# A change to a kernel

A Trainium2 kernel in raw Bass. Each change is traced through the code before it is run; then its result is given, and at the end why.

## The inputs

The reference program's inputs, by name, type and shape:

~~~text
x: float32 [2, 128, 256]
ctx_1024: float32 [2, 2048, 128]
mask_BxS2_bf1: bool [2, 2048]
L0_xattn_Wq: float32 [256, 2048]
L0_xattn_Wk: float32 [128, 1024]
L0_xattn_Wv: float32 [128, 1024]
L0_xattn_Wo: float32 [2048, 256]
L0_attn_in_proj_w: float32 [1288, 256]
L0_attn_conv_w: float32 [768, 1, 4]
L0_attn_conv_b: float32 [768]
L0_attn_A_log: float32 [8]
L0_attn_D: float32 [8]
L0_attn_dt_bias: float32 [8]
L0_attn_norm_w: float32 [512]
L0_attn_out_proj_w: float32 [256, 512]
L0_ffn_gate_w: float32 [16, 256]
L0_ffn_w1: float32 [16, 256, 176]
L0_ffn_w2: float32 [16, 176, 256]
L0_ffn_sw1: float32 [1, 256, 176]
L0_ffn_sw2: float32 [1, 176, 256]
~~~

## The kernel

This version passes the check below. Parts that the changes do not touch are left out, as marked.

~~~python
from contextlib import ExitStack
import concourse.bass as bass
from concourse import mybir
ALU = mybir.AluOpType
ACT = mybir.ActivationFunctionType
AX_X = mybir.AxisListType.X
F32 = mybir.dt.float32
F32R = mybir.dt.float32r
BF16 = mybir.dt.bfloat16
U8 = mybir.dt.uint8
P = 128
B = 2
D = 256
KT = D // P
S = 2048
ST = S // P
BANK = 512
NB = S // BANK
NKV = 8
SCALE = float(P) ** -0.5
MASKED = -1e30
DI = 512
NH = 8
HD = DI // NH
C = P // 2
NX = 6
NI = 2 * DI + 2 * P + NH
CW = 4
WARM_START, WARM_SSM, WARM_CONV, WARM_EXPERTS = 20, 32, 20, 24
E = 16
H = 176
NM = 24
G = 4
TPB = 4
LAG = 2
NPK = NM + LAG
PART = 32
W3 = 3 * PART
N_VEC = 2
EPS = 1e-5
def cross_attention_ssm_moe(nc, x, ctx, ctx_t, mask, wqk, wvo, win_t, small_by_row, small_by_head, wout_t, w_packs,
                            expert_rows, out):
    with ExitStack() as stack:
        def sem(name):
            return stack.enter_context(nc.semaphore(name))
        def psum(name, shape):
            return stack.enter_context(nc.psum_tensor(name, shape, F32))
        def sbuf_in(scope):
            return lambda name, shape, dt=F32: scope.enter_context(nc.sbuf_tensor(name, shape, dt))
        sc_ps = psum("sc_ps", [P, NB, BANK])
        tr_ps = psum("tr_ps", [P, 2, BANK])
        pv_ps = psum("pv_ps", [P, BANK])
        misc_ps = psum("misc_ps", [P, BANK])
        keep = sbuf_in(stack)
        x_sb = keep("x_sb", [P, B, D])
        ident = keep("ident", [P, P])
        after = keep("after", [P, P])
        after_in = keep("after_in", [P, P])
        upto = keep("upto", [P, P])
        upto_c = keep("upto_c", [P, C])
        win = keep("win", [P, KT, NI])
        by_row = keep("by_row", [P, NX * CW + NX + DI // P + KT * E])
        by_head = keep("by_head", [P, 3, NH])
        a_rate = keep("a_rate", [P, NH])
        any_valid = keep("any_valid", [P, B])
        stats = keep("stats", [P, B, 6])
# ... lines 67 to 114 left out
        l_sb = sbuf_in(late)
        x1 = l_sb("x1", [P, B, D])
        xn2 = l_sb("xn2", [P, B, D])
        x2T = l_sb("x2T", [P, KT, B * P])
        wout = l_sb("wout", [P, DI // P, D])
        conv = l_sb("conv", [P, NX, B, P])
        xc = l_sb("xc", [P, NX, B, P])
        dtv = l_sb("dtv", [P, 14, B, NH])
        dt = l_sb("dt", [P, B, NH])
        a_dt = l_sb("a_dt", [P, B, NH])
# ... lines 125 to 127 left out
        bc = l_sb("bc", [P, B, P])
        bc_in = l_sb("bc_in", [P, B, P])
        mT = l_sb("mT", [P, B, NH, P])
        xdt = l_sb("xdt", [P, B, NH, HD])
        xd = l_sb("xd", [P, B, NH, HD])
        xq = l_sb("xq", [P, B, 2, NH, HD])
        y_off = l_sb("y_off", [P, B, NH, HD])
        y_add = l_sb("y_add", [P, B, NH, HD])
        sz = l_sb("sz", [P, B, DI])
        y1 = l_sb("y1", [P, B, DI])
        y2 = l_sb("y2", [P, B, DI])
# ... lines 139 to 143 left out
        x2 = l_sb("x2", [P, B, D])
        xn3 = l_sb("xn3", [P, B, D])
# ... lines 146 to 152 left out
        pairs = l_sb("pairs", [P, B * G, 6])
        gsum = l_sb("gsum", [P, B, G])
        low_g = l_sb("low_g", [P, G, G])
        low_e = l_sb("low_e", [P, E, E])
        cmp_g = l_sb("cmp_g", [P, 3, B, G, G])
        rank_g = l_sb("rank_g", [P, B, G])
        sel_g = l_sb("sel_g", [P, B, G])
        cand = l_sb("cand", [P, B, E])
        cmp_e = l_sb("cmp_e", [P, 3, B, E, E])
        rank_e = l_sb("rank_e", [P, B, E])
        sel_e = l_sb("sel_e", [P, B, E])
        wsel = l_sb("wsel", [P, B, E])
        wsum = l_sb("wsum", [P, B])
# ... lines 166 to 176 left out
        hc_lo = l_sb("hc_lo", [P, 4, B * P], F32R)
        res = l_sb("res", [P, B, D])
        late.close()
        cut = [0, NX * CW, NX * CW + NX, NX * CW + NX + DI // P, NX * CW + NX + DI // P + KT * E]
        convw = by_row[:, cut[0]:cut[1]].rearrange("p (j w) -> p j w", w=CW)
        convb, normw = by_row[:, cut[1]:cut[2]], by_row[:, cut[2]:cut[3]]
        gate = by_row[:, cut[3]:cut[4]].rearrange("p (k e) -> p k e", e=E)
        alog, dskip, dtb = (by_head[:, k] for k in range(3))
        x_in, mask_in, vec_in, rows_in = sem("x_in"), sem("mask_in"), sem("vec_in"), sem("rows_in")
        ctxT_in = [sem(f"ctxT_in{b}") for b in range(B)]
        ctx_in = [sem(f"ctx_in{b}") for b in range(B)]
# ... lines 188 to 190 left out
        const_set, const_ok, split_hi, split_lo = sem("const_set"), sem("const_ok"), sem("split_hi"), sem("split_lo")
# ... lines 192 to 203 left out
        dt_ps, dt_abs, dt_exp, dt_one, dt_ln, a_ok = sem("dt_ps"), sem("dt_abs"), sem("dt_exp"), sem("dt_one"), sem("dt_ln"), sem("a_ok")
        xbc_ps, tap0, taps, xc_ok, z_ps, sz_ok = sem("xbc_ps"), sem("tap0"), sem("taps"), sem("xc_ok"), sem("z_ps"), sem("sz_ok")
        steps0_ok, steps1_ok, seg_ps, decay_ok = sem("steps0_ok"), sem("steps1_ok"), sem("seg_ps"), sem("decay_ok")
        ends_ps, ends_ok, xq_ok, off_ps = sem("ends_ps"), sem("ends_ok"), sem("xq_ok"), sem("off_ps")
        g_ps, bc_ok, bcin_ok, xh_ps, xdt_ok, mT_ok = sem("g_ps"), sem("bc_ok"), sem("bcin_ok"), sem("xh_ps"), sem("xdt_ok"), sem("mT_ok")
        ssm_ps, y2_ok, sq_ok, ss_ok, rinv_ok = sem("ssm_ps"), sem("y2_ok"), sem("sq_ok"), sem("ss_ok"), sem("rinv_ok")
        yT_ps, yT_ok, o_ps, x2_ok = sem("yT_ps"), sem("yT_ok"), sem("o_ps"), sem("x2_ok")
        dve_step = sem("dve_step")
        order_set, order_ok = sem("order_set"), sem("order_ok")
        gate_ps, sg_ok, comb_ok, combT_ps, combT_ok = sem("gate_ps"), sem("sg_ok"), sem("comb_ok"), sem("combT_ps"), sem("combT_ok")
        x3hi_ok, x3_ok, packhi_ok, pack_ok = sem("x3hi_ok"), sem("x3_ok"), sem("packhi_ok"), sem("pack_ok")
        h_ps, c_ps, h_act, hc_ok, hchi_ok, h_ok = sem("h_ps"), sem("c_ps"), sem("h_act"), sem("hc_ok"), sem("hchi_ok"), sem("h_ok")
# ... lines 216 to 243 left out
            def refill(r, k):
                sp.wait_ge(pack_ok, TPB * r + (k + 1 - TPB))
                sp.dma_start(packs[:, k], w_packs[TPB * r + k]).then_inc(packs_in[k], 16)
# ... lines 247 to 256 left out
        def _(pool):
# ... lines 258 to 268 left out
            def split_wqk(i):
                pool.wait_ge(wqk_in, 16 * i + 16)
                pool.wait_ge(qk_ps, i)
                pool.tensor_tensor(wqk_hi[:], wqk_sb[:], zero[:].broadcast_to(list(wqk_sb.shape)), ALU.add).then_inc(wqk_high, 1)
                pool.wait_ge(wqk_high, i + 1)
                pool.tensor_tensor(wqk_lo[:], wqk_sb[:], wqk_hi[:].bitcast(F32), ALU.subtract).then_inc(wqk_split, 1)
            def split_wvo(i, first):
                pool.wait_ge(wvo_in, 16 * i + 16)
                if not first:
                    pool.wait_ge(fold_ps, i)
                pool.tensor_tensor(wvo_hi[:], wvo_sb[:], zero[:].broadcast_to(list(wvo_sb.shape)), ALU.add).then_inc(wvo_high, 1)
                pool.wait_ge(wvo_high, i + 1)
                pool.tensor_tensor(wvo_lo[:], wvo_sb[:], wvo_hi[:].bitcast(F32), ALU.subtract).then_inc(wvo_split, 1)
# ... lines 282 to 303 left out
            def low_fold(i):
                pool.wait_ge(foldraw_ok, i)
                pool.tensor_tensor(fold_lo[:], fold_raw[:], fold_hi[:].bitcast(F32), ALU.subtract).then_inc(fold_ok, 1)
            def add_y(p, pp):
                pool.wait_ge(y_read, p + 2)
                for h in range(2):
                    pool.wait_ge(y_ok, 2 * p + h + 1)
                    pool.tensor_tensor(yacc[:, pp], yacc[:, pp], y_new[:, h], ALU.add).then_inc(y_ok, 1)
# ... lines 312 to 322 left out
            pool.wait_ge(var_ok, 2)
            pool.tensor_tensor(rstd[:], vare[:], mhalf[:], ALU.pow).then_inc(rstd_ok, 1)
            pool.memset(low_g[:], 1.0).then_inc(order_set, 1)
            pool.memset(low_e[:], 1.0).then_inc(order_set, 1)
            pool.memset(comb3[:], 0.0).then_inc(order_set, 1)
            pool.wait_ge(a_ok, 1)
            pool.tensor_tensor(steps[:, 1], a_dt[:, 1].unsqueeze(2).broadcast_to([P, NH, C]),
                               upto_c[:].unsqueeze(1).broadcast_to([P, NH, C]), ALU.mult).then_inc(steps1_ok, 1)
            pool.wait_ge(order_set, 3)
            pool.memset(comb3[:, :, E], 1.0).then_inc(order_ok, 1)
            pool.affine_select(out=low_g[:], in_=low_g[:], compare_op=ALU.is_gt, fill=0.0, base=0,
                               pattern=[[1, G], [-1, G]], channel_multiplier=0).then_inc(order_ok, 1)
            pool.affine_select(out=low_e[:], in_=low_e[:], compare_op=ALU.is_gt, fill=0.0, base=0,
                               pattern=[[1, E], [-1, E]], channel_multiplier=0).then_inc(order_ok, 1)
            pool.wait_ge(vec_in, 16 * N_VEC)
            pool.wait_ge(wout_in, 16)
            for j in range(DI // P):
                pool.tensor_scalar(wout[:, j], wout[:, j], normw[:, j:j + 1], 1.0, ALU.mult, ALU.mult).then_inc(wout_ok, 1)
            pool.wait_ge(ends_ok, 1)
            for b in range(B):
                pool.wait_ge(xdt_ok, b + 1)
                for c in range(2):
                    rows_c = slice(0, (c + 1) * C)
# ... lines 346 to 348 left out
            def low_pack(p, k):
                pool.wait_ge(packhi_ok, p + 1)
                pool.tensor_tensor(packs_lo[:, k], packs[:, k], packs_hi[:, k].bitcast(F32), ALU.subtract).then_inc(pack_ok, 1)
# ... lines 352 to 362 left out
        def pair_of(u):
            return u // 2
        @block.tensor
        def _(pe):
            def turn_tokens(src, done):
                for k in range(KT):
                    for b in range(B):
                        last = nc.tensor.transpose(tr_ps[:, 0, (k * B + b) * P:(k * B + b + 1) * P],
                                                   src[:, b, k * P:(k + 1) * P], ident[:])
                last.then_inc(done, 1)
            def split_products(dst, w_hi, w_lo, x_hi, x_lo, begins, ends):
                nc.tensor.matmul(dst, w_hi, x_hi, start=begins, stop=False)
                nc.tensor.matmul(dst, w_hi, x_lo, start=False, stop=False)
                return nc.tensor.matmul(dst, w_lo, x_hi, start=False, stop=ends)
            def project_q():
                for h in range(2):
                    for k in range(KT):
                        w, ts = slice(k * 2 * P + h * P, k * 2 * P + (h + 1) * P), slice(k * B * P, (k + 1) * B * P)
                        last = split_products(misc_ps[:, h * B * P:(h + 1) * B * P], wqk_hi[:, w], wqk_lo[:, w],
                                              xnT_hi[:, ts], xnT_lo[:, ts], k == 0, k == KT - 1)
                last.then_inc(q_ps, 1)
            def fold_k():
                split_products(misc_ps[:], wqk_hi[:, KT * 2 * P:], wqk_lo[:, KT * 2 * P:], qT_hi[:], qT_lo[:],
                               True, True).then_inc(qk_ps, 1)
            def fold_v():
                split_products(misc_ps[:], wvo_hi[:, 0:P], wvo_lo[:, 0:P], wvo_hi[:, P:], wvo_lo[:, P:],
                               True, True).then_inc(fold_ps, 1)
            def unit_scores(n, b, h, first):
                cols = slice(h * B * P + b * P, h * B * P + (b + 1) * P)
                for j in range(NB):
                    if not first:
                        pe.wait_ge(masked, 4 * n + (j - 3))
                    js = slice(j * BANK, (j + 1) * BANK)
                    nc.tensor.matmul(sc_ps[:, j], qk_hi[:, cols], ctxT_hi[b][:, js], start=True, stop=False)
                    nc.tensor.matmul(sc_ps[:, j], qk_hi[:, cols], ctxT_lo[b][:, js], start=False, stop=False)
                    nc.tensor.matmul(sc_ps[:, j], qk_lo[:, cols], ctxT_hi[b][:, js],
                                     start=False, stop=True).then_inc(scores, 1)
# ... lines 400 to 409 left out
            def pair_pv(pp, t):
                nc.tensor.matmul(pv_ps[:], ctx_hi[pp][:, t], pt[pp][:, t], start=(t == 0), stop=False)
                last = nc.tensor.matmul(pv_ps[:, 0:2 * P], ctx_lo[pp][:, t], pt[pp][:, t, 0:2 * P],
                                        start=False, stop=(t == ST - 1))
                if t == ST - 1:
                    last.then_inc(pv, 1)
            def pair_y():
                for h in range(2):
                    ts, ds = slice(h * P, (h + 1) * P), slice(h * D, (h + 1) * D)
                    last = split_products(misc_ps[:, ds], outT_hi[:, ts], outT_lo[:, ts], fold_hi[:, ds], fold_lo[:, ds],
                                          True, True)
                last.then_inc(y_ps, 1)
# ... lines 422 to 475 left out
            def keep_clock(bank, turns):
                for n in range(turns):
                    nc.tensor.transpose(bank[:, 0:P], ident[:], ident[:])
# ... lines 479 to 526 left out
                                                win[:, k, DI + j * P:DI + (j + 1) * P], x2T[:, k],
                                                start=(k == 0), stop=(k == KT - 1))
                last.then_inc(xbc_ps, 1)
            for b in range(B):
                for k in range(KT):
                    last = nc.tensor.matmul(sc_ps[:, 3] if b == 0 else pv_ps[:], x2T[:, k, b * P:(b + 1) * P],
                                            win[:, k, 0:DI], start=(k == 0), stop=(k == KT - 1))
                last.then_inc(z_ps, 1)
                if b == 0:
                    pe.wait_ge(const_ok, 8)
                    pe.wait_ge(a_ok, 1)
                    for k, tri in enumerate((after, after_in, upto)):
                        last = nc.tensor.matmul(tr_ps[:, 1, k * B * NH:(k + 1) * B * NH], tri[:],
                                                a_dt[:].rearrange("p b h -> p (b h)"), start=True, stop=True)
                    last.then_inc(ends_ps, 1)
                    pe.wait_ge(steps0_ok, 1)
                else:
                    pe.wait_ge(steps1_ok, 1)
                    pe.wait_ge(ends_ok, 1)
                nc.tensor.matmul(tr_ps[:, b], after_in[:], steps[:, b].rearrange("p h t -> p (h t)"),
                                 start=True, stop=True).then_inc(seg_ps, 1)
            pe.wait_ge(dt_abs, 1)
            keep_clock(misc_ps, WARM_CONV)
            pe.wait_ge(xc_ok, 1)
            for b in range(B):
                last = nc.tensor.matmul(misc_ps[:, b * P:(b + 1) * P], xc[:, 4, b], xc[:, 5, b], start=True, stop=True)
            last.then_inc(g_ps, 1)
            pe.wait_ge(xc_ok, 3)
            for b in range(B):
                for j in range(4):
                    last = nc.tensor.transpose(sc_ps[:, b, j * P:(j + 1) * P], xc[:, j, b], ident[:])
                last.then_inc(xh_ps, 1)
            for b in range(B):
                pe.wait_ge(bc_ok, 1)
                pe.wait_ge(sz_ok, b + 1)
                for c in range(2):
                    pe.wait_ge(xq_ok, 2 * b + c + 1)
                    rows_c = slice(0, (c + 1) * C)
                    last = nc.tensor.matmul((sc_ps[:, 3] if b == 0 else pv_ps[:])[c * C:(c + 1) * C],
                                            bc[rows_c, b, c * C:(c + 1) * C],
                                            xq[rows_c, b, c].rearrange("p h d -> p (h d)"), start=True, stop=True)
                last.then_inc(off_ps, 1)
                pe.wait_ge(mT_ok, b + 1)
                for h in range(NH):
                    last = nc.tensor.matmul((sc_ps[:, 2] if b == 0 else misc_ps[:])[:, h * HD:(h + 1) * HD], mT[:, b, h], xdt[:, b, h],
                                            start=True, stop=True)
                last.then_inc(ssm_ps, 1)
            for b in range(B):
                pe.wait_ge(y2_ok, b + 1)
                if b == 0:
# ... lines 577 to 579 left out
                last.then_inc(yT_ps, 1)
            pe.wait_ge(wout_ok, DI // P)
            for b in range(B):
                pe.wait_ge(yT_ok, b + 1)
# ... lines 584 to 596 left out
            def hidden(m, k):
                pe.wait_ge(pack_ok, m + 1)
                for kt in range(KT):
                    w = slice(kt * P, (kt + 1) * P)
                    last = split_products(sc_ps[:, k, 0:B * P], packs_hi[:, k, w], packs_lo[:, k, w],
                                          x3T_hi[:, kt], x3T_lo[:, kt], kt == 0, kt == KT - 1)
                last.then_inc(h_ps, 1)
# ... lines 604 to 613 left out
            def expert_out(m, k, begins, ends):
                pe.wait_ge(h_ok, m - 1)
                for b in range(B):
                    ts, ks = slice(b * P, (b + 1) * P), (k - LAG) % TPB
                    last = split_products((pv_ps if b == 0 else misc_ps)[:, 0:D], hc_hi[:, ks, ts], hc_lo[:, ks, ts],
                                          packs_hi[:, k, KT * P:], packs_lo[:, k, KT * P:], begins, ends)
                last.then_inc(h_used, 1)
            pe.wait_ge(x2_ok, B)
            pe.wait_ge(x3_ok, 1)
            for k in range(TPB):
                hidden(k, k)
            pe.wait_ge(comb_ok, 1)
            for b in range(B):
                last = nc.tensor.transpose(misc_ps[0:W3, b * P:(b + 1) * P], comb3[:, b], ident[:])
            last.then_inc(combT_ps, 1)
# ... lines 629 to 639 left out
        def _(act):
            def split_high(dst, src, arrived):
                act.wait_ge(arrived, 16)
                nc.scalar.copy(dst, src).then_inc(split_hi, 1)
# ... lines 644 to 679 left out
            def divide_y(p, pp):
                act.wait_ge(y_ps, p + 1)
                act.wait_ge(recips, p + 1)
                act.wait_ge(y_ok, 2 * p + 1)
                for h in range(2):
                    last = nc.scalar.activation(y_new[:, h], misc_ps[:, h * D:(h + 1) * D], ACT.Copy, scale=rz[:, pp, h:h + 1])
                last.then_inc(y_read, 1)
            def high_outT(p):
                act.wait_ge(pv_read, p + 1)
                nc.scalar.copy(outT_hi[:], outT[:]).then_inc(outThi_ok, 1)
            def high_parts(m, mu):
                for g in range(4):
                    act.wait_ge(turned, 4 * m + (g + 1))
                    nc.scalar.copy(pt[mu // 2][:, 4 * g:4 * g + 4, (mu % 2) * P:(mu % 2 + 1) * P],
                                   tr_ps[:, g % 2].rearrange("p (s t) -> p s t", s=4)).then_inc(turned_hi, 1)
            def exponentials(n, u):
                act.wait_ge(negmax, n + 1)
                nc.scalar.activation(probs[:, u % 2], probs[:, u % 2], ACT.Exp, bias=nmax[:, u % 2:u % 2 + 1], scale=1.0,
                                     accum_out=zsum[:, u:u + 1]).then_inc(exps, 1)
# ... lines 699 to 719 left out
            act.wait_ge(vec_in, 16 * N_VEC)
            nc.scalar.activation(a_rate[:], alog, ACT.Exp).then_inc(ahead_exp, 1)
            act.wait_ge(xnT_ps, 2)
            nc.scalar.copy(x2T[:].rearrange("p k t -> p (k t)"), tr_ps[:, 0]).then_inc(xnT_ok, 1)
            act.wait_ge(dt_abs, 1)
            nc.scalar.activation(dtv[:, 4], dtv[:, 3], ACT.Exp).then_inc(dt_exp, 1)
            def first_tap(order, c):
                act.wait_ge(xbc_ps, order + 1)
                for j in (2 * c, 2 * c + 1):
                    last = nc.scalar.activation(conv[:, j], sc_ps[:, c].rearrange("p (j b t) -> p j b t", j=2, b=B)[:, j % 2],
                                                ACT.Identity, bias=convb[:, j:j + 1], scale=convw[:, j, CW - 1:CW])
                last.then_inc(tap0, 1)
            first_tap(0, 2)
            act.wait_ge(dt_one, 1)
            nc.scalar.activation(dtv[:, 8], dtv[:, 5], ACT.Ln).then_inc(dt_ln, 1)
            first_tap(1, 0)
            first_tap(2, 1)
            act.wait_ge(ends_ps, 1)
            nc.scalar.activation(ends[:].rearrange("p k b h -> p (k b h)"), tr_ps[:, 1, 0:3 * B * NH], ACT.Exp).then_inc(ends_ok, 1)
            for b in range(B):
                act.wait_ge(seg_ps, b + 1)
                nc.scalar.activation(decay[:, b].rearrange("p h t -> p (h t)"), tr_ps[:, b], ACT.Exp).then_inc(decay_ok, 1)
            for order, c in enumerate((2, 0, 1)):
                act.wait_ge(taps, 6 * (order + 1))
                nc.scalar.activation(xc[:, 2 * c:2 * c + 2], conv[:, 2 * c:2 * c + 2], ACT.Silu).then_inc(xc_ok, 1)
            for b in range(B):
                act.wait_ge(z_ps, b + 1)
                nc.scalar.activation(sz[:, b], sc_ps[:, 3] if b == 0 else pv_ps[:], ACT.Silu).then_inc(sz_ok, 1)
            def high_pack(p, r, k):
                act.wait_ge(packs_in[k], 16 * r + 16)
                nc.scalar.copy(packs_hi[:, k], packs[:, k]).then_inc(packhi_ok, 1)
            for k in range(TPB):
                high_pack(k, 0, k)
            for b in range(B):
                act.wait_ge(y2_ok, b + 1)
                nc.scalar.activation(ysq[:, b], y2[:, b], ACT.Square, accum_out=ss[:, b:b + 1]).then_inc(sq_ok, 1)
                act.wait_ge(yT_ps, b + 1)
                nc.scalar.copy(yT[:, b].rearrange("p j t -> p (j t)"), tr_ps[:, b]).then_inc(yT_ok, 1)
            act.wait_ge(xnT_ps, 3)
            nc.scalar.copy(x3T[:].rearrange("p k t -> p (k t)"), tr_ps[:, 0]).then_inc(xnT_ok, 1)
            nc.scalar.copy(x3T_hi[:].rearrange("p k t -> p (k t)"), tr_ps[:, 0]).then_inc(x3hi_ok, 1)
            act.wait_ge(gate_ps, 1)
            nc.scalar.activation(sg[:].rearrange("p b e -> p (b e)"), pv_ps[:, 0:B * E], ACT.Sigmoid).then_inc(sg_ok, 1)
            def expert_act(m, k, first):
                act.wait_ge(h_ps, m + 1)
                if not first:
                    act.wait_ge(hc_ok, m - 3)
                nc.scalar.activation(hs[:, k], sc_ps[:, k, 0:B * P], ACT.Silu).then_inc(h_act, 1)
            for k in range(TPB):
                expert_act(k, k, True)
# ... lines 770 to 775 left out
            def expert_step(r, k, more):
                m = TPB * r + k
                expert_act(m, k, False)
                if more:
                    act.wait_ge(h_used, m - 2)
                    high_pack(m + 3, r if k == 0 else r + 1, (k + 3) % TPB)
# ... lines 782 to 787 left out
        def _(dve):
            def measure(src, b, turn):
                nc.vector.bn_stats(stats[:, b], src[:, b]).then_inc(bn_done, 1)
                dve.wait_ge(bn_done, B * (turn - 1) + b + 1)
                nc.vector.bn_aggr(mv[:, b], stats[:, b]).then_inc(mv_ok, 1)
            def normalise(dst, src, turn, first=0):
                for b in range(first, B):
                    measure(src, b, turn)
                dve.wait_ge(mv_ok, B * turn)
                nc.vector.tensor_scalar(vare[:], mv[:, :, 1], EPS, None, ALU.add).then_inc(var_ok, 1)
                dve.wait_ge(rstd_ok, turn)
                for b in range(B):
                    nc.vector.tensor_scalar(dst[:, b], src[:, b], mv[:, b, 0:1], rstd[:, b:b + 1],
                                            ALU.subtract, ALU.mult).then_inc(xn_ok, 1)
            def low_context(half):
                dve.wait_ge(split_T0, 1)
                cols = slice(half * S // 2, (half + 1) * S // 2)
                nc.vector.tensor_tensor(ctxT_lo[0][:, cols], ctxT_raw[0][:, cols], ctxT_hi[0][:, cols].bitcast(F32),
                                        ALU.subtract).then_inc(split_T0, 1)
            def penalties(b):
                nc.vector.tensor_scalar(pen[:, b], mask_u8[:, b], -1.0, -MASKED, ALU.add, ALU.mult).then_inc(pen_ok, 1)
                dve.wait_ge(pen_ok, b + 1)
            def valid(n, u):
                dve.wait_ge(negmax, n + 1)
                nc.vector.tensor_scalar(any_valid[:, u // 2:u // 2 + 1], nmax[:, u % 2:u % 2 + 1], -MASKED / 2, None,
                                        ALU.is_lt).then_inc(any_ok, 1)
            def take_outT(p):
                dve.wait_ge(pv, p + 1)
                nc.vector.tensor_reduce(outT[:], pv_ps[:].rearrange("p (z t) -> p t z", z=2), AX_X, ALU.add).then_inc(pv_read, 1)
            def take_y(p, pp):
                dve.wait_ge(y_ps, p + 1)
                dve.wait_ge(recips, p + 1)
                for h in range(2):
                    dve.wait_ge(y_ok, 2 * p + h + 1)
                    nc.vector.scalar_tensor_tensor(out=yacc[:, pp], in0=misc_ps[:, h * D:(h + 1) * D], scalar=rz[:, pp, h:h + 1],
                                                   in1=yacc[:, pp], op0=ALU.mult, op1=ALU.add).then_inc(y_ok, 1)
            def low_part(m, mu, g):
                dve.wait_ge(turned_hi, 4 * m + (g + 1))
                c = (mu % 2) * P
                t4 = slice(4 * g, 4 * g + 4)
                nc.vector.tensor_tensor(pt[mu // 2][:, t4, 2 * P + c:3 * P + c], tr_ps[:, g % 2].rearrange("p (s t) -> p s t", s=4),
                                        pt[mu // 2][:, t4, c:c + P].bitcast(F32), ALU.subtract).then_inc(turned_lo, 1)
            def low_copy(lo, src, hi, high, turn, done):
                dve.wait_ge(high, turn)
                nc.vector.tensor_tensor(lo[:], src, hi[:].bitcast(F32), ALU.subtract).then_inc(done, 1)
            def low_q(turn):
                low_copy(qk_lo, misc_ps[:], qk_hi, qkhi_ok, turn, qk_ok)
            def recip(p, pp, units):
                dve.wait_ge(exps, units)
                nc.vector.reciprocal(rz[:, pp], zsum[:, 2 * pp:2 * pp + 2]).then_inc(recips, 1)
# ... lines 838 to 892 left out
            def add_attention(b):
                dve.wait_ge(y_ok, 4 * NKV - 1 + 2 * b)
                nc.vector.scalar_tensor_tensor(out=x1[:, b], in0=yacc[:, b], scalar=any_valid[:, b:b + 1], in1=x_sb[:, b],
                                               op0=ALU.mult, op1=ALU.add).then_inc(x1_ok, 1)
                dve.wait_ge(x1_ok, b + 1)
# ... lines 898 to 906 left out
            def link(ins):
                done[0] += 1
                ins.then_inc(dve_step, 1)
                dve.wait_ge(dve_step, done[0])
# ... lines 911 to 918 left out
            nc.vector.tensor_tensor(nab, neg, pos, ALU.subtract).then_inc(dt_abs, 1)
            def other_taps(order, c):
                dve.wait_ge(tap0, order + 1)
                for n in range(6):
                    j, k = 2 * c + n % 2, n // 2 + 1
                    if n >= 2:
                        dve.wait_ge(taps, 6 * order + n - 1)
                    nc.vector.scalar_tensor_tensor(
                        out=conv[:, j, :, k:], in0=sc_ps[:, c].rearrange("p (j b t) -> p j b t", j=2, b=B)[:, j % 2, :, 0:P - k],
                        scalar=convw[:, j, CW - 1 - k:CW - k], in1=conv[:, j, :, k:], op0=ALU.mult, op1=ALU.add).then_inc(taps, 1)
            other_taps(0, 2)
            dve.wait_ge(dt_exp, 1)
            link(nc.vector.tensor_scalar(u1, e, 1.0, None, ALU.add))
            nc.vector.tensor_scalar(um, u1, -1.0, None, ALU.add).then_inc(dt_one, 1)
            dve.wait_ge(dt_one, 1)
            link(nc.vector.tensor_scalar(one, um, 0.0, None, ALU.is_equal))
# ... lines 935 to 942 left out
            nc.vector.scalar_tensor_tensor(out=a_dt[:], in0=dt[:], scalar=-1.0, in1=a_rate[:].unsqueeze(1).broadcast_to([P, B, NH]),
                                           op0=ALU.mult, op1=ALU.mult).then_inc(a_ok, 1)
            dve.wait_ge(a_ok, 1)
            dve.wait_ge(const_ok, 8)
            nc.vector.tensor_tensor(steps[:, 0], a_dt[:, 0].unsqueeze(2).broadcast_to([P, NH, C]),
                                    upto_c[:].unsqueeze(1).broadcast_to([P, NH, C]), ALU.mult).then_inc(steps0_ok, 1)
            other_taps(1, 0)
            other_taps(2, 1)
            dve.wait_ge(g_ps, 1)
            nc.vector.tensor_copy(bc[:].rearrange("p b t -> p (b t)"), misc_ps[:, 0:B * P]).then_inc(bc_ok, 1)
            dve.wait_ge(bc_ok, 1)
            nc.vector.tensor_tensor(bc_in[:], bc[:], upto[:].unsqueeze(1).broadcast_to([P, B, P]), ALU.mult).then_inc(bcin_ok, 1)
            for b in range(B):
                dve.wait_ge(xh_ps, b + 1)
                heads = sc_ps[:, b].rearrange("p (h d) -> p h d", h=NH)
                nc.vector.tensor_tensor(xdt[:, b], heads, dt[:, b].unsqueeze(2).broadcast_to([P, NH, HD]), ALU.mult).then_inc(xdt_ok, 1)
                link(nc.vector.tensor_tensor(xd[:, b], heads, dskip.unsqueeze(2).broadcast_to([P, NH, HD]), ALU.mult))
                dve.wait_ge(bcin_ok, 1)
                dve.wait_ge(decay_ok, b + 1)
                nc.vector.tensor_tensor(mT[:, b].rearrange("p h (c t) -> p h c t", c=2),
                                        decay[:, b].unsqueeze(2).broadcast_to([P, NH, 2, C]),
                                        bc_in[:, b].rearrange("p (c t) -> p c t", c=2).unsqueeze(1).broadcast_to([P, NH, 2, C]),
                                        ALU.mult).then_inc(mT_ok, 1)
            for b in range(B):
                dve.wait_ge(off_ps, b + 1)
                dve.wait_ge(ends_ok, 1)
                link(nc.vector.tensor_tensor(y_off[:, b], (sc_ps[:, 3] if b == 0 else pv_ps[:]).rearrange("p (h d) -> p h d", h=NH),
                                             ends[:, 2, b].unsqueeze(2).broadcast_to([P, NH, HD]), ALU.mult))
                link(nc.vector.tensor_tensor(y_add[:, b], y_off[:, b], xd[:, b], ALU.add))
                dve.wait_ge(ssm_ps, b + 1)
                link(nc.vector.tensor_tensor(y1[:, b], sc_ps[:, 2] if b == 0 else misc_ps[:], y_add[:, b].rearrange("p h d -> p (h d)"), ALU.add))
                dve.wait_ge(sz_ok, b + 1)
                nc.vector.tensor_tensor(y2[:, b], y1[:, b], sz[:, b], ALU.mult).then_inc(y2_ok, 1)
            dve.wait_ge(sq_ok, B)
            nc.vector.tensor_scalar(sse[:], ss[:], 1.0 / DI, EPS, ALU.mult, ALU.add).then_inc(ss_ok, 1)
            dve.wait_ge(rinv_ok, 1)
            for b in range(B):
                dve.wait_ge(o_ps, b + 1)
                nc.vector.scalar_tensor_tensor(out=x2[:, b], in0=sc_ps[:, b, 0:D], scalar=rinv[:, b:b + 1],
                                               in1=x1[:, b], op0=ALU.mult, op1=ALU.add).then_inc(x2_ok, 1)
            dve.wait_ge(x2_ok, B)
            normalise(xn3, x2, 3)
            dve.wait_ge(x3hi_ok, 1)
            nc.vector.tensor_tensor(x3T_lo[:].rearrange("p k t -> p (k t)"), tr_ps[:, 0],
                                    x3T_hi[:].rearrange("p k t -> p (k t)").bitcast(F32), ALU.subtract).then_inc(x3_ok, 1)
# ... lines 988 to 992 left out
            link(nc.vector.tensor_reduce(gsum[:].rearrange("p b g -> p (b g)"), pairs[:], AX_X, ALU.max))
            def two_best(val, n, low, cmp, rank, sel):
                mine = val[:].unsqueeze(3).broadcast_to([P, B, n, n])
                theirs = val[:].unsqueeze(2).broadcast_to([P, B, n, n])
                link(nc.vector.tensor_tensor(cmp[:, 0], theirs, mine, ALU.is_equal))
                for b in range(B):
                    last = nc.vector.tensor_tensor(cmp[:, 1, b], cmp[:, 0, b], low[:], ALU.mult)
                link(last)
                link(nc.vector.tensor_tensor(cmp[:, 2], theirs, mine, ALU.is_gt))
                link(nc.vector.tensor_tensor(cmp[:, 0], cmp[:, 2], cmp[:, 1], ALU.add))
                link(nc.vector.tensor_reduce(rank[:], cmp[:, 0], AX_X, ALU.add))
                link(nc.vector.tensor_scalar(sel[:], rank[:], 1.5, None, ALU.is_lt))
            dve.wait_ge(order_ok, 3)
            two_best(gsum, G, low_g, cmp_g, rank_g, sel_g)
            link(nc.vector.tensor_tensor(cand[:].rearrange("p b (g k) -> p (b g) k", k=E // G), sg4,
                                         sel_g[:].rearrange("p b g -> p (b g)").unsqueeze(2).broadcast_to([P, B * G, E // G]), ALU.mult))
            two_best(cand, E, low_e, cmp_e, rank_e, sel_e)
            link(nc.vector.tensor_tensor(wsel[:], cand[:], sel_e[:], ALU.mult))
            link(nc.vector.tensor_reduce(wsum[:], wsel[:], AX_X, ALU.add))
            link(nc.vector.tensor_scalar(wsum[:], wsum[:], 1e-20, None, ALU.add))
# ... lines 1013 to 1038 left out
def kernel(x, ctx_1024, mask_BxS2_bf1, L0_xattn_Wq, L0_xattn_Wk, L0_xattn_Wv, L0_xattn_Wo, L0_attn_in_proj_w,
# ... lines 1040 to 1044 left out
    def flat(a):
        return np.ascontiguousarray(np.asarray(a))
# ... lines 1047 to 1061 left out
            expert_rows[part * PART + e, e * H:(e + 1) * H] = 0x3F80
    small_by_row = np.concatenate([
        flat(L0_attn_conv_w).reshape(NX, P, CW).transpose(1, 0, 2).reshape(P, NX * CW), flat(L0_attn_conv_b).reshape(NX, P).T,
        flat(L0_attn_norm_w).reshape(DI // P, P).T, flat(L0_ffn_gate_w).T.reshape(KT, P, E).transpose(1, 0, 2).reshape(P, KT * E),
    ], axis=1)
    small_by_head = np.concatenate([flat(L0_attn_A_log), flat(L0_attn_D), flat(L0_attn_dt_bias)])
    arrays = {
        "x": flat(x), "ctx": ctx, "ctx_t": ctx.transpose(0, 2, 1), "mask": flat(mask_BxS2_bf1).view(np.uint8),
        "wqk": np.concatenate([wq, wk_t], axis=2), "wvo": np.concatenate([wv_t, wo], axis=2),
# ... lines 1071 to 1076 left out
    args = [nc.dram_tensor(name, a.shape, mybir.dt.from_np(a.dtype), kind="ExternalInput").ap() for name, a in arrays.items()]
    out = nc.dram_tensor("out", (B, P, D), F32, kind="ExternalOutput").ap()
# ... lines 1079 to 1081 left out
~~~

## The check

Each version is built for the chip and then run in the instruction-level simulator with its race detector on. The run must end, and the outputs must be finite and agree with the reference within bounds. A version can fail by a data race, a semaphore race, a deadlock, NaN or inf, wrong values, a read of memory that it has not written, or a refusal by the build. The simulator fills memory that was never written with NaN and refuses most reads of bytes that still belong to an earlier tile.

## Change 1, to the kernel above

~~~diff
--- before.py
+++ after.py
@@ -26,7 +26,7 @@
 NX = 6
 NI = 2 * DI + 2 * P + NH
 CW = 4
-WARM_START, WARM_SSM, WARM_CONV, WARM_EXPERTS = 20, 32, 20, 24
+WARM_START, WARM_SSM, WARM_CONV, WARM_EXPERTS, WARM_GATE = 20, 32, 10, 24, 24
 E = 16
 H = 176
 NM = 24
@@ -59,8 +59,8 @@
         upto = keep("upto", [P, P])
         upto_c = keep("upto_c", [P, C])
         win = keep("win", [P, KT, NI])
-        by_row = keep("by_row", [P, NX * CW + NX + DI // P + KT * E])
-        by_head = keep("by_head", [P, 3, NH])
+        by_row = keep("by_row", [P, NX * CW + NX + 2 * (DI // P) + KT * E + E])
+        by_head = keep("by_head", [P, 2, NH])
         a_rate = keep("a_rate", [P, NH])
         any_valid = keep("any_valid", [P, B])
         stats = keep("stats", [P, B, 6])
@@ -129,10 +129,9 @@
         bc_in = l_sb("bc_in", [P, B, P])
         mT = l_sb("mT", [P, B, NH, P])
         xdt = l_sb("xdt", [P, B, NH, HD])
-        xd = l_sb("xd", [P, B, NH, HD])
+        skip = l_sb("skip", [P, DI // P, P])
         xq = l_sb("xq", [P, B, 2, NH, HD])
         y_off = l_sb("y_off", [P, B, NH, HD])
-        y_add = l_sb("y_add", [P, B, NH, HD])
         sz = l_sb("sz", [P, B, DI])
         y1 = l_sb("y1", [P, B, DI])
         y2 = l_sb("y2", [P, B, DI])
@@ -153,13 +152,16 @@
         pairs = l_sb("pairs", [P, B * G, 6])
         gsum = l_sb("gsum", [P, B, G])
         low_g = l_sb("low_g", [P, G, G])
-        low_e = l_sb("low_e", [P, E, E])
         cmp_g = l_sb("cmp_g", [P, 3, B, G, G])
         rank_g = l_sb("rank_g", [P, B, G])
         sel_g = l_sb("sel_g", [P, B, G])
         cand = l_sb("cand", [P, B, E])
-        cmp_e = l_sb("cmp_e", [P, 3, B, E, E])
-        rank_e = l_sb("rank_e", [P, B, E])
+        best = l_sb("best", [P, 2, B])
+        ties = l_sb("ties", [P, 2, B, E])
+        placed = l_sb("placed", [P, 2, B, E])
+        place = l_sb("place", [P, 2, B])
+        picked = l_sb("picked", [P, 2, B, E])
+        others = l_sb("others", [P, B, E])
         sel_e = l_sb("sel_e", [P, B, E])
         wsel = l_sb("wsel", [P, B, E])
         wsum = l_sb("wsum", [P, B])
@@ -177,11 +179,14 @@
         hc_lo = l_sb("hc_lo", [P, 4, B * P], F32R)
         res = l_sb("res", [P, B, D])
         late.close()
-        cut = [0, NX * CW, NX * CW + NX, NX * CW + NX + DI // P, NX * CW + NX + DI // P + KT * E]
+        cut = [0]
+        for width in (NX * CW, NX, DI // P, DI // P, KT * E, E):
+            cut.append(cut[-1] + width)
         convw = by_row[:, cut[0]:cut[1]].rearrange("p (j w) -> p j w", w=CW)
         convb, normw = by_row[:, cut[1]:cut[2]], by_row[:, cut[2]:cut[3]]
-        gate = by_row[:, cut[3]:cut[4]].rearrange("p (k e) -> p k e", e=E)
-        alog, dskip, dtb = (by_head[:, k] for k in range(3))
+        dskip, places = by_row[:, cut[3]:cut[4]], by_row[:, cut[5]:cut[6]]
+        gate = by_row[:, cut[4]:cut[5]].rearrange("p (k e) -> p k e", e=E)
+        alog, dtb = (by_head[:, k] for k in range(2))
         x_in, mask_in, vec_in, rows_in = sem("x_in"), sem("mask_in"), sem("vec_in"), sem("rows_in")
         ctxT_in = [sem(f"ctxT_in{b}") for b in range(B)]
         ctx_in = [sem(f"ctx_in{b}") for b in range(B)]
@@ -209,6 +214,7 @@
         ssm_ps, y2_ok, sq_ok, ss_ok, rinv_ok = sem("ssm_ps"), sem("y2_ok"), sem("sq_ok"), sem("ss_ok"), sem("rinv_ok")
         yT_ps, yT_ok, o_ps, x2_ok = sem("yT_ps"), sem("yT_ok"), sem("o_ps"), sem("x2_ok")
         dve_step = sem("dve_step")
+        skip_ok = sem("skip_ok")
         order_set, order_ok = sem("order_set"), sem("order_ok")
         gate_ps, sg_ok, comb_ok, combT_ps, combT_ok = sem("gate_ps"), sem("sg_ok"), sem("comb_ok"), sem("combT_ps"), sem("combT_ok")
         x3hi_ok, x3_ok, packhi_ok, pack_ok = sem("x3hi_ok"), sem("x3_ok"), sem("packhi_ok"), sem("pack_ok")
@@ -323,17 +329,16 @@
             pool.wait_ge(var_ok, 2)
             pool.tensor_tensor(rstd[:], vare[:], mhalf[:], ALU.pow).then_inc(rstd_ok, 1)
             pool.memset(low_g[:], 1.0).then_inc(order_set, 1)
-            pool.memset(low_e[:], 1.0).then_inc(order_set, 1)
             pool.memset(comb3[:], 0.0).then_inc(order_set, 1)
             pool.wait_ge(a_ok, 1)
             pool.tensor_tensor(steps[:, 1], a_dt[:, 1].unsqueeze(2).broadcast_to([P, NH, C]),
                                upto_c[:].unsqueeze(1).broadcast_to([P, NH, C]), ALU.mult).then_inc(steps1_ok, 1)
-            pool.wait_ge(order_set, 3)
+            pool.wait_ge(order_set, 2)
             pool.memset(comb3[:, :, E], 1.0).then_inc(order_ok, 1)
             pool.affine_select(out=low_g[:], in_=low_g[:], compare_op=ALU.is_gt, fill=0.0, base=0,
                                pattern=[[1, G], [-1, G]], channel_multiplier=0).then_inc(order_ok, 1)
-            pool.affine_select(out=low_e[:], in_=low_e[:], compare_op=ALU.is_gt, fill=0.0, base=0,
-                               pattern=[[1, E], [-1, E]], channel_multiplier=0).then_inc(order_ok, 1)
+            for j in range(DI // P):
+                pool.tensor_scalar(skip[:, j], ident[:], dskip[:, j:j + 1], 1.0, ALU.mult, ALU.mult).then_inc(skip_ok, 1)
             pool.wait_ge(vec_in, 16 * N_VEC)
             pool.wait_ge(wout_in, 16)
             for j in range(DI // P):
@@ -527,24 +532,25 @@
                                                 win[:, k, DI + j * P:DI + (j + 1) * P], x2T[:, k],
                                                 start=(k == 0), stop=(k == KT - 1))
                 last.then_inc(xbc_ps, 1)
-            for b in range(B):
-                for k in range(KT):
-                    last = nc.tensor.matmul(sc_ps[:, 3] if b == 0 else pv_ps[:], x2T[:, k, b * P:(b + 1) * P],
-                                            win[:, k, 0:DI], start=(k == 0), stop=(k == KT - 1))
-                last.then_inc(z_ps, 1)
+            pe.wait_ge(const_ok, 8)
+            pe.wait_ge(a_ok, 1)
+            for k, tri in enumerate((after, after_in, upto)):
+                last = nc.tensor.matmul(tr_ps[:, 1, k * B * NH:(k + 1) * B * NH], tri[:],
+                                        a_dt[:].rearrange("p b h -> p (b h)"), start=True, stop=True)
+            last.then_inc(ends_ps, 1)
+            for b in range(B):
                 if b == 0:
-                    pe.wait_ge(const_ok, 8)
-                    pe.wait_ge(a_ok, 1)
-                    for k, tri in enumerate((after, after_in, upto)):
-                        last = nc.tensor.matmul(tr_ps[:, 1, k * B * NH:(k + 1) * B * NH], tri[:],
-                                                a_dt[:].rearrange("p b h -> p (b h)"), start=True, stop=True)
-                    last.then_inc(ends_ps, 1)
                     pe.wait_ge(steps0_ok, 1)
                 else:
                     pe.wait_ge(steps1_ok, 1)
                     pe.wait_ge(ends_ok, 1)
                 nc.tensor.matmul(tr_ps[:, b], after_in[:], steps[:, b].rearrange("p h t -> p (h t)"),
                                  start=True, stop=True).then_inc(seg_ps, 1)
+            for b in range(B):
+                for k in range(KT):
+                    last = nc.tensor.matmul(sc_ps[:, 3] if b == 0 else pv_ps[:], x2T[:, k, b * P:(b + 1) * P],
+                                            win[:, k, 0:DI], start=(k == 0), stop=(k == KT - 1))
+                last.then_inc(z_ps, 1)
             pe.wait_ge(dt_abs, 1)
             keep_clock(misc_ps, WARM_CONV)
             pe.wait_ge(xc_ok, 1)
@@ -556,7 +562,16 @@
                 for j in range(4):
                     last = nc.tensor.transpose(sc_ps[:, b, j * P:(j + 1) * P], xc[:, j, b], ident[:])
                 last.then_inc(xh_ps, 1)
-            for b in range(B):
+            pe.wait_ge(skip_ok, DI // P)
+            for b in range(B):
+                pe.wait_ge(mT_ok, b + 1)
+                y_ps_b = sc_ps[:, 2] if b == 0 else misc_ps[:]
+                for j in range(DI // P):
+                    nc.tensor.matmul(y_ps_b[:, j * P:(j + 1) * P], xc[:, j, b], skip[:, j], start=True, stop=False)
+                for h in range(NH):
+                    last = nc.tensor.matmul(y_ps_b[:, h * HD:(h + 1) * HD], mT[:, b, h], xdt[:, b, h],
+                                            start=False, stop=True)
+                last.then_inc(ssm_ps, 1)
                 pe.wait_ge(bc_ok, 1)
                 pe.wait_ge(sz_ok, b + 1)
                 for c in range(2):
@@ -566,11 +581,6 @@
                                             bc[rows_c, b, c * C:(c + 1) * C],
                                             xq[rows_c, b, c].rearrange("p h d -> p (h d)"), start=True, stop=True)
                 last.then_inc(off_ps, 1)
-                pe.wait_ge(mT_ok, b + 1)
-                for h in range(NH):
-                    last = nc.tensor.matmul((sc_ps[:, 2] if b == 0 else misc_ps[:])[:, h * HD:(h + 1) * HD], mT[:, b, h], xdt[:, b, h],
-                                            start=True, stop=True)
-                last.then_inc(ssm_ps, 1)
             for b in range(B):
                 pe.wait_ge(y2_ok, b + 1)
                 if b == 0:
@@ -622,6 +632,7 @@
             pe.wait_ge(x3_ok, 1)
             for k in range(TPB):
                 hidden(k, k)
+            keep_clock(misc_ps, WARM_GATE)
             pe.wait_ge(comb_ok, 1)
             for b in range(B):
                 last = nc.tensor.transpose(misc_ps[0:W3, b * P:(b + 1) * P], comb3[:, b], ident[:])
@@ -729,9 +740,9 @@
                     last = nc.scalar.activation(conv[:, j], sc_ps[:, c].rearrange("p (j b t) -> p j b t", j=2, b=B)[:, j % 2],
                                                 ACT.Identity, bias=convb[:, j:j + 1], scale=convw[:, j, CW - 1:CW])
                 last.then_inc(tap0, 1)
-            first_tap(0, 2)
             act.wait_ge(dt_one, 1)
             nc.scalar.activation(dtv[:, 8], dtv[:, 5], ACT.Ln).then_inc(dt_ln, 1)
+            first_tap(0, 2)
             first_tap(1, 0)
             first_tap(2, 1)
             act.wait_ge(ends_ps, 1)
@@ -739,9 +750,12 @@
             for b in range(B):
                 act.wait_ge(seg_ps, b + 1)
                 nc.scalar.activation(decay[:, b].rearrange("p h t -> p (h t)"), tr_ps[:, b], ACT.Exp).then_inc(decay_ok, 1)
+            nc.scalar.preload_act_table_set("silu_and_others")
             for order, c in enumerate((2, 0, 1)):
                 act.wait_ge(taps, 6 * (order + 1))
                 nc.scalar.activation(xc[:, 2 * c:2 * c + 2], conv[:, 2 * c:2 * c + 2], ACT.Silu).then_inc(xc_ok, 1)
+            act.wait_ge(g_ps, 1)
+            nc.scalar.copy(bc[:].rearrange("p b t -> p (b t)"), misc_ps[:, 0:B * P]).then_inc(bc_ok, 1)
             for b in range(B):
                 act.wait_ge(z_ps, b + 1)
                 nc.scalar.activation(sz[:, b], sc_ps[:, 3] if b == 0 else pv_ps[:], ACT.Silu).then_inc(sz_ok, 1)
@@ -755,6 +769,7 @@
                 nc.scalar.activation(ysq[:, b], y2[:, b], ACT.Square, accum_out=ss[:, b:b + 1]).then_inc(sq_ok, 1)
                 act.wait_ge(yT_ps, b + 1)
                 nc.scalar.copy(yT[:, b].rearrange("p j t -> p (j t)"), tr_ps[:, b]).then_inc(yT_ok, 1)
+            nc.scalar.preload_act_table_set("sigmoid_and_others")
             act.wait_ge(xnT_ps, 3)
             nc.scalar.copy(x3T[:].rearrange("p k t -> p (k t)"), tr_ps[:, 0]).then_inc(xnT_ok, 1)
             nc.scalar.copy(x3T_hi[:].rearrange("p k t -> p (k t)"), tr_ps[:, 0]).then_inc(x3hi_ok, 1)
@@ -926,7 +941,6 @@
                     nc.vector.scalar_tensor_tensor(
                         out=conv[:, j, :, k:], in0=sc_ps[:, c].rearrange("p (j b t) -> p j b t", j=2, b=B)[:, j % 2, :, 0:P - k],
                         scalar=convw[:, j, CW - 1 - k:CW - k], in1=conv[:, j, :, k:], op0=ALU.mult, op1=ALU.add).then_inc(taps, 1)
-            other_taps(0, 2)
             dve.wait_ge(dt_exp, 1)
             link(nc.vector.tensor_scalar(u1, e, 1.0, None, ALU.add))
             nc.vector.tensor_scalar(um, u1, -1.0, None, ALU.add).then_inc(dt_one, 1)
@@ -946,31 +960,34 @@
             dve.wait_ge(const_ok, 8)
             nc.vector.tensor_tensor(steps[:, 0], a_dt[:, 0].unsqueeze(2).broadcast_to([P, NH, C]),
                                     upto_c[:].unsqueeze(1).broadcast_to([P, NH, C]), ALU.mult).then_inc(steps0_ok, 1)
+            other_taps(0, 2)
             other_taps(1, 0)
             other_taps(2, 1)
             dve.wait_ge(g_ps, 1)
-            nc.vector.tensor_copy(bc[:].rearrange("p b t -> p (b t)"), misc_ps[:, 0:B * P]).then_inc(bc_ok, 1)
-            dve.wait_ge(bc_ok, 1)
-            nc.vector.tensor_tensor(bc_in[:], bc[:], upto[:].unsqueeze(1).broadcast_to([P, B, P]), ALU.mult).then_inc(bcin_ok, 1)
-            for b in range(B):
+            nc.vector.tensor_tensor(bc_in[:], misc_ps[:, 0:B * P].rearrange("p (b t) -> p b t", b=B),
+                                    upto[:].unsqueeze(1).broadcast_to([P, B, P]), ALU.mult).then_inc(bcin_ok, 1)
+            def x_dt(b):
                 dve.wait_ge(xh_ps, b + 1)
-                heads = sc_ps[:, b].rearrange("p (h d) -> p h d", h=NH)
-                nc.vector.tensor_tensor(xdt[:, b], heads, dt[:, b].unsqueeze(2).broadcast_to([P, NH, HD]), ALU.mult).then_inc(xdt_ok, 1)
-                link(nc.vector.tensor_tensor(xd[:, b], heads, dskip.unsqueeze(2).broadcast_to([P, NH, HD]), ALU.mult))
+                nc.vector.tensor_tensor(xdt[:, b], sc_ps[:, b].rearrange("p (h d) -> p h d", h=NH),
+                                        dt[:, b].unsqueeze(2).broadcast_to([P, NH, HD]), ALU.mult).then_inc(xdt_ok, 1)
+            def decayed(b):
                 dve.wait_ge(bcin_ok, 1)
                 dve.wait_ge(decay_ok, b + 1)
                 nc.vector.tensor_tensor(mT[:, b].rearrange("p h (c t) -> p h c t", c=2),
                                         decay[:, b].unsqueeze(2).broadcast_to([P, NH, 2, C]),
                                         bc_in[:, b].rearrange("p (c t) -> p c t", c=2).unsqueeze(1).broadcast_to([P, NH, 2, C]),
                                         ALU.mult).then_inc(mT_ok, 1)
+            x_dt(0)
+            x_dt(1)
+            decayed(0)
+            decayed(1)
+            dve.wait_ge(ends_ok, 1)
             for b in range(B):
                 dve.wait_ge(off_ps, b + 1)
-                dve.wait_ge(ends_ok, 1)
                 link(nc.vector.tensor_tensor(y_off[:, b], (sc_ps[:, 3] if b == 0 else pv_ps[:]).rearrange("p (h d) -> p h d", h=NH),
                                              ends[:, 2, b].unsqueeze(2).broadcast_to([P, NH, HD]), ALU.mult))
-                link(nc.vector.tensor_tensor(y_add[:, b], y_off[:, b], xd[:, b], ALU.add))
                 dve.wait_ge(ssm_ps, b + 1)
-                link(nc.vector.tensor_tensor(y1[:, b], sc_ps[:, 2] if b == 0 else misc_ps[:], y_add[:, b].rearrange("p h d -> p (h d)"), ALU.add))
+                link(nc.vector.tensor_tensor(y1[:, b], sc_ps[:, 2] if b == 0 else misc_ps[:], y_off[:, b].rearrange("p h d -> p (h d)"), ALU.add))
                 dve.wait_ge(sz_ok, b + 1)
                 nc.vector.tensor_tensor(y2[:, b], y1[:, b], sz[:, b], ALU.mult).then_inc(y2_ok, 1)
             dve.wait_ge(sq_ok, B)
@@ -980,8 +997,10 @@
                 dve.wait_ge(o_ps, b + 1)
                 nc.vector.scalar_tensor_tensor(out=x2[:, b], in0=sc_ps[:, b, 0:D], scalar=rinv[:, b:b + 1],
                                                in1=x1[:, b], op0=ALU.mult, op1=ALU.add).then_inc(x2_ok, 1)
-            dve.wait_ge(x2_ok, B)
-            normalise(xn3, x2, 3)
+                dve.wait_ge(x2_ok, b + 1)
+                if b == 0:
+                    measure(x2, 0, 3)
+            normalise(xn3, x2, 3, 1)
             dve.wait_ge(x3hi_ok, 1)
             nc.vector.tensor_tensor(x3T_lo[:].rearrange("p k t -> p (k t)"), tr_ps[:, 0],
                                     x3T_hi[:].rearrange("p k t -> p (k t)").bitcast(F32), ALU.subtract).then_inc(x3_ok, 1)
@@ -1002,11 +1021,22 @@
                 link(nc.vector.tensor_tensor(cmp[:, 0], cmp[:, 2], cmp[:, 1], ALU.add))
                 link(nc.vector.tensor_reduce(rank[:], cmp[:, 0], AX_X, ALU.add))
                 link(nc.vector.tensor_scalar(sel[:], rank[:], 1.5, None, ALU.is_lt))
-            dve.wait_ge(order_ok, 3)
+            dve.wait_ge(order_ok, 2)
             two_best(gsum, G, low_g, cmp_g, rank_g, sel_g)
             link(nc.vector.tensor_tensor(cand[:].rearrange("p b (g k) -> p (b g) k", k=E // G), sg4,
                                          sel_g[:].rearrange("p b g -> p (b g)").unsqueeze(2).broadcast_to([P, B * G, E // G]), ALU.mult))
-            two_best(cand, E, low_e, cmp_e, rank_e, sel_e)
+            for turn in range(2):
+                now = (cand if turn == 0 else others)[:]
+                link(nc.vector.tensor_reduce(best[:, turn], now, AX_X, ALU.max))
+                link(nc.vector.tensor_tensor(ties[:, turn], now, best[:, turn].unsqueeze(2).broadcast_to([P, B, E]), ALU.is_equal))
+                link(nc.vector.tensor_tensor(placed[:, turn], ties[:, turn], places.unsqueeze(1).broadcast_to([P, B, E]), ALU.mult))
+                link(nc.vector.tensor_reduce(place[:, turn], placed[:, turn], AX_X, ALU.max))
+                link(nc.vector.tensor_tensor(picked[:, turn], placed[:, turn],
+                                             place[:, turn].unsqueeze(2).broadcast_to([P, B, E]), ALU.is_equal))
+                if turn == 0:
+                    link(nc.vector.scalar_tensor_tensor(out=others[:], in0=picked[:, 0], scalar=-4.0, in1=cand[:],
+                                                        op0=ALU.mult, op1=ALU.add))
+            link(nc.vector.tensor_tensor(sel_e[:], picked[:, 0], picked[:, 1], ALU.add))
             link(nc.vector.tensor_tensor(wsel[:], cand[:], sel_e[:], ALU.mult))
             link(nc.vector.tensor_reduce(wsum[:], wsel[:], AX_X, ALU.add))
             link(nc.vector.tensor_scalar(wsum[:], wsum[:], 1e-20, None, ALU.add))
@@ -1062,9 +1092,10 @@
             expert_rows[part * PART + e, e * H:(e + 1) * H] = 0x3F80
     small_by_row = np.concatenate([
         flat(L0_attn_conv_w).reshape(NX, P, CW).transpose(1, 0, 2).reshape(P, NX * CW), flat(L0_attn_conv_b).reshape(NX, P).T,
-        flat(L0_attn_norm_w).reshape(DI // P, P).T, flat(L0_ffn_gate_w).T.reshape(KT, P, E).transpose(1, 0, 2).reshape(P, KT * E),
+        flat(L0_attn_norm_w).reshape(DI // P, P).T, np.repeat(flat(L0_attn_D), HD).reshape(DI // P, P).T, flat(L0_ffn_gate_w).T.reshape(KT, P, E).transpose(1, 0, 2).reshape(P, KT * E),
+        np.broadcast_to(np.arange(E, 0, -1, dtype=np.float32), (P, E)),
     ], axis=1)
-    small_by_head = np.concatenate([flat(L0_attn_A_log), flat(L0_attn_D), flat(L0_attn_dt_bias)])
+    small_by_head = np.concatenate([flat(L0_attn_A_log), flat(L0_attn_dt_bias)])
     arrays = {
         "x": flat(x), "ctx": ctx, "ctx_t": ctx.transpose(0, 2, 1), "mask": flat(mask_BxS2_bf1).view(np.uint8),
         "wqk": np.concatenate([wq, wk_t], axis=2), "wvo": np.concatenate([wv_t, wo], axis=2),
~~~

### Trace

1. The diff, hunk by hunk.
   - Constants: `WARM_CONV` 20 to 10, new `WARM_GATE` = 24.
   - `by_row` widens to 24+6+8+32+16 = 86 columns; `by_head` shrinks to `[P, 2, NH]`.
   - `xd`, `y_add`, `low_e`, `cmp_e`, `rank_e` go; `skip`, `best`, `ties`, `placed`, `place`, `picked`, `others` come.
   - `cut` is rebuilt; `dskip`, `places`, `gate`, `alog`, `dtb` are re-sliced.
   - New semaphore `skip_ok`.
   - Pool: `low_e` dropped, `order_set` wait 3 to 2, four `skip[:, j]` writes.
   - PE: the ends and seg matmuls move ahead of z; skip products join the SSM bank (`sc_ps[:, 2]` or `misc_ps`), now ahead of the off products; `keep_clock(misc_ps, WARM_GATE)` added.
   - ACT: Ln before `first_tap(0, 2)`, two table preloads, the `bc` copy taken over from DVE.
   - DVE: `other_taps(0, 2)` later, `bc_in` reads PSUM, `xd`/`y_add` removed, `measure(x2, 0, 3)` early, expert choice rewritten.
   - Host: `small_by_row` and `small_by_head` repacked.

2. Packed inputs. The cuts are 0, 24, 30, 34, 38, 70, 86. The host concatenates conv w (24), conv b (6), norm (4), repeated D (4), gate (32), places (16). Same order, 86 columns. `np.repeat(D, 64).reshape(4, 128).T` puts D of channel 128j+p at `[p, j]`, which matches the channel layout of `xc[:, j, b]`. `by_head` holds A_log then dt_bias, matching `alog, dtb`. The input DMA lines are left out.

3. Does pool read `dskip` before it arrives? The skip writes stand above `pool.wait_ge(vec_in, 16 * N_VEC)`. Pool has, however, passed `pool.wait_ge(a_ok, 1)`. `a_ok` comes from an instruction that reads `a_rate`, written by ACT only after `act.wait_ge(vec_in, 16 * N_VEC)`. The DVE wait joining `ahead_exp` to that read is in left-out lines, so the chain rests partly on those. `ident` was already used by PE in token transposes that feed `x2T` and hence `a_ok`. `skip` is fp32 SBUF, with `[P, 1]` scalars: legal on Pool. PE waits `skip_ok` 4, the number of increments.

4. Order counts. `order_set` now gets `low_g` and `comb3`: 2. `order_ok` gets the `comb3` column and the affine select: 2, and DVE waits 2. Closed.

5. Does the reorder deadlock? ACT does Exp (`dt_exp`), then waits `dt_one`. DVE reaches `dt_one` without `other_taps(0, 2)`, needing only `dt_exp`. Ln then feeds `a_ok`. `first_tap(0, 2)` needs only `xbc_ps`, which PE issues before its `a_ok` wait. PE then does ends, and seg 0 after `steps0_ok`, which DVE signals before any taps. Seg 1 needs `steps1_ok` (pool, after `a_ok`) and `ends_ok` (ACT, after three first taps). No cycle.

6. The later half of the same reorder. The taps reach 18; ACT gives `xc_ok` 1, then PE gives `g_ps`, `xc_ok` 3 gives `xh_ps`. DVE does `x_dt(0)`, `x_dt(1)`, `decayed(0)`, `decayed(1)`; none waits on the off products. PE waits `mT_ok` 1, issues the SSM group, then waits `bc_ok`, `sz_ok` and `xq_ok`. ACT's `bc` copy precedes the sz activations and needs only `g_ps`. `ssm_ps` and `off_ps` both reach DVE. No wait is met by the wrong increment.

7. Bank reuse. `sc_ps[:, 2]` was last read by first tap and taps of c=2, done before `xc_ok` 3. For b=1 PE writes `misc_ps` after `mT_ok` 2 (DVE's `bc_in` read precedes it) and after `bc_ok` 1, passed at b=0 (ACT's read). `sc_ps[:, 3]` is rewritten after `sz_ok` 1, `pv_ps` after `sz_ok` 2. `keep_clock(misc_ps, WARM_GATE)` comes after `x2_ok` 2, so `y1` has long read `misc_ps`. Each rewrite has its wait.

8. Do ACT and DVE read `misc_ps` unordered? `nc.scalar.copy(bc..., misc_ps...)` and the `bc_in` product each wait `g_ps` 1 and nothing orders one against the other. The Trainium skill, on PSUM, counts two engines reading one bank and quadrant in the same cycle as a collision. In the likely timing DVE finishes its 18th tap and reads 256 columns at once, while ACT must first run the third Silu over 512 columns, so the reads probably miss each other. Neither read changes bytes. This is a possible fault, not one present on every schedule.

9. The SSM bank, run by hand for b=0. `y_ps_b` is `sc_ps[:, 2]`: one bank, 512 fp32 columns, all 128 partitions. The lines are `matmul(y_ps_b[:, j * P:(j + 1) * P], xc[:, j, b], skip[:, j], start=True, stop=False)` for j = 0..3, then `matmul(y_ps_b[:, h * HD:(h + 1) * HD], mT[:, b, h], xdt[:, b, h], start=False, stop=True)` for h = 0..7. Shapes: `xc` has channels on partitions and tokens free, `skip` is diagonal, so the product is D·x as [token, channel]. The algebra is right. Do the bits survive to the second loop?

10. The Trainium skill, on the PSUM accumulation bits, says a matmul with the first flag clears the bits of the whole 2 KiB bank over the quadrants it writes, not only its own columns; data stays. Trip j=0 sets bits on columns 0-127. Trip j=1 clears the whole bank and sets 128-255. Trip j=2 leaves only 256-383 set. Trip j=3 leaves only 384-511 set. Columns 0-383 still hold D·x but with clear bits.

11. Second loop. h=0 writes columns 0-63 with `start=False`: bits clear, so it overwrites and D·x is lost. h=1 to h=5 cover 64-383 and do likewise. h=6 and h=7 cover 384-511, where bits are set, and add properly. For b=1 `misc_ps` follows the same course. PE completes matmuls in program order, so this is certain. Six of eight heads lose the skip term; the old `y_add` line that supplied it is gone, and `y1` adds only `y_off`. The result is finite and wrong.

12. Could another printed group excuse this? `project_q` also puts two groups in one bank, but each h finishes k=0 and k=1 before the next start, so a cleared bit harms nothing. The ends products are single matmuls. The new loop is different: four groups stay open at once.

13. Expert choice. Turn 0 finds the maximum, `places` 16..1 breaks ties to the lowest index, and `others` subtracts 4 from the pick, below every sigmoid product. Turn 1 picks the next. `placed` at a tie is at least 1, so non-tied zeros never match. `sel_e` is the sum; every step is linked.

14. Norm counts. `measure(x2, 0, 3)` waits `bn_done` 5; b=1 waits 6; `normalise` waits `mv_ok` 6. `x2_ok` is waited at 1 and 2 before the reads. Closed. The preloads precede Silu and Sigmoid; their builder behaviour is unseen.

15. Weighing. The bank clear in steps 10 and 11 occurs on every schedule and drops D·x for channels 0-383 of both batches, which feeds `y1`, the norm and the output. The unordered pair of reads in step 8 is the only rival, and only if read against read in one bank is reported. The forecast is finite output outside the bounds.

Verdict before the run: it gives wrong values (chance of passing: 10 in 100).

### Result

The version failed with a data race.

~~~text
PsumBankConflict: PSUM bank conflict (core 0): Activation READ(misc_ps) and the earlier DVE READ(misc_ps) both use PSUM bank 7, partitions 0-31, and nothing orders them: the earlier instruction is DVE instruction #673 and engine Activation is only synchronized with DVE instructions through #672.
Prior Instruction I-2551 : DVE TensorTensor wait:S[g_ps]>=1 out=[dt.float32@bc_in_set:[[256, 128], [1, 256]]] in=[dt.float32@misc_ps_set:[[512, 128], [1, 256]], dt.float32@upto_set:[[128, 128], [0, 2], [1, 128]]] op=AluOpType.mult  update:S[bcin_ok]++1
Current Instruction I-1912 : ACT TensorCopy wait:S[g_ps]>=1 out=[dt.float32@bc_set:[[256, 128], [1, 256]]] in=[dt.float32@misc_ps_set:[[512, 128], [1, 256]]]  update:S[bc_ok]++1
~~~

## Trying a fix

Step 8 found it: ACT I-1912 (`bc` copy) and DVE I-2551, instruction #673 (`bc_in`), read `misc_ps`, bank 7, after `g_ps`; ACT is synchronized only through #672. ACT must wait for `bcin_ok`. The patch also closes each skip group before the next start, mending step 11's overwrite.

~~~diff
--- before.py
+++ after.py
@@ -569,7 +569,7 @@
                 for j in range(DI // P):
                     nc.tensor.matmul(y_ps_b[:, j * P:(j + 1) * P], xc[:, j, b], skip[:, j], start=True, stop=False)
-                for h in range(NH):
-                    last = nc.tensor.matmul(y_ps_b[:, h * HD:(h + 1) * HD], mT[:, b, h], xdt[:, b, h],
-                                            start=False, stop=True)
+                    for h in range(j * P // HD, (j + 1) * P // HD):
+                        last = nc.tensor.matmul(y_ps_b[:, h * HD:(h + 1) * HD], mT[:, b, h], xdt[:, b, h],
+                                                start=False, stop=True)
                 last.then_inc(ssm_ps, 1)
                 pe.wait_ge(bc_ok, 1)
@@ -756,4 +756,5 @@
                 nc.scalar.activation(xc[:, 2 * c:2 * c + 2], conv[:, 2 * c:2 * c + 2], ACT.Silu).then_inc(xc_ok, 1)
             act.wait_ge(g_ps, 1)
+            act.wait_ge(bcin_ok, 1)
             nc.scalar.copy(bc[:].rearrange("p b t -> p (b t)"), misc_ps[:, 0:B * P]).then_inc(bc_ok, 1)
             for b in range(B):
~~~

`bcin_ok` rises once, after the DVE read, so the ACT read is ordered behind it. DVE reaches that product without needing `bc`, so no cycle arises. Each skip product is now followed by its two heads before another start clears the bank; all eight heads still run and `ssm_ps` counts stay. The remaining risk is a fault that the first one hid, in the table preloads or left-out lines. Chance of passing: 82 in 100.

The patched version stopped with an error in the simulator.

~~~text
RuntimeError: I-1311: start=False matmul into sc_ps outside an open accumulation group in that PSUM bank (none started, already stopped, or the data belongs to another group): missing start=True?
~~~

### A second try, on top of the first

The first cause held as far as this run shows: the `misc_ps` conflict is not reported, but the patch fell short in the skip groups it regrouped. I-1311 is a `start=False` matmul into `sc_ps` with no open group. For j=0 the skip product opens the group on columns 0-127; head 0 carries the change's `stop=True` and closes it; head 1, likely I-1311, then adds to a stopped group. In `pair_pv` a narrower matmul adds inside a wider group, and only the last one carries the stop, although it names just 256 of 512 columns; so the width is not at fault. Each four-way group needs one stop, on its second head: `(h + 1) * HD` equals `(j + 1) * P` at h = 1, 3, 5, 7. The same line serves `misc_ps` for b=1.

~~~diff
--- before.py
+++ after.py
@@ -571,5 +571,5 @@
                     for h in range(j * P // HD, (j + 1) * P // HD):
                         last = nc.tensor.matmul(y_ps_b[:, h * HD:(h + 1) * HD], mT[:, b, h], xdt[:, b, h],
-                                                start=False, stop=True)
+                                                start=False, stop=((h + 1) * HD == (j + 1) * P))
                 last.then_inc(ssm_ps, 1)
                 pe.wait_ge(bc_ok, 1)
~~~

Each group now runs skip product, even head, odd head with the stop, and the next start meets a closed group. Both heads find set bits and add, so the skip term survives for all eight heads. No wait, count or tile changes. The risk left is that the stop is kept per column, which `pair_pv` speaks against, or a later fault in the expert choice or preloads. Chance of passing: 84 in 100.

The patched version passed the check.

The run confirms that the patched version passes; it was not run on a chip. The patch cures the faults: ACT's `misc_ps` read follows DVE's, and each skip group is summed and stopped before the next start. It gives up any overlap of those two reads; the kept `g_ps` wait is implied by `bcin_ok`. The wait was never run with the change's own grouping, so step 11's overwrite is unproven by any run. The second try's edit to the stop only satisfies the check: by the PSUM page that step 10 cites, the last flag has no observable effect on hardware, so on a chip the first try would already form the same sums. The second try's "four-way group" is one of four groups of three matmuls, a skip product and its two heads.

## Why change 1 failed

The deciding rule comes from the message and the Trainium skill: on PSUM, two engines on one bank and quadrant need an order, reads against reads included. In the kernel before the change only DVE read this product from `misc_ps`, copying it to `bc` and forming `bc_in` from SBUF.

The first try showed a second fault, against a rule of the check. In the check, by the message, each of this kernel's `start=False` matmuls must fall in a group that is open in its bank, and here a stop on a part of the group's columns closes it. The change stops at each head, though two heads add to one skip product. Before the change each head was a whole group, with `start=True, stop=True`, and `y_add` supplied the skip term.

On a chip, overlapping reads raise a collision error and return mostly wrong data, by the skill page. Whether these two would overlap is not run: DVE may finish during the third Silu.

The trace in hindsight. Step 8 found the exact pair, then dismissed it: "the reads probably miss each other" and "Neither read changes bytes". Step 15 ranked it lower. It treated the pair as a matter of timing; the check names a race detector, and the two `g_ps` waits already showed a missing order on every schedule. Step 8's "not one present on every schedule" is therefore false of the missing order, though a collision on a chip does depend on timing. "Neither read changes bytes" is true, but it does not make the pair harmless: by the page that step 8 cited, colliding reads mostly return wrong data. The result reports the race and shows no outputs, so the forecast of wrong values named the wrong failure.

Steps 9 and 10, and the overwrite in step 11, stand by the zero-region rule, though no run shows the loss. Step 11's h=6 and h=7 would also "add properly" on a chip, where the stop has no observable effect. For the check, step 11 passed over the stops: the first try, in its own grouping, kept `stop=True` on each head and the simulator refused it. For the change too "finite and wrong" was not assured, and step 15's "only rival" leaves a refusal by the simulator out. The patched version stops each group once, at its second head.

To carry over. When a change lets two engines access one PSUM bank and quadrant, reads against reads included, look for an order between the two accesses, direct or through other waits; a shared wait on the producer does not order them. Do not discount the pair on estimated timing when a race detector judges it. When several matmuls add into one group, check the starts, which clear the bank's bits on a chip, and for this check the stops too: only the group's last matmul may close it.
